# Transformer layer with self-attention, cross-attention and a top-two mixture-of-experts feed-forward

A Trainium2 kernel in raw Bass, and a series of changes to it. Each change is traced through the code, then its result is given.

The kernel runs self-attention, cross-attention, routing and feed-forward one after another, each with its own instruction stream per engine and explicit semaphores. In the attention parts, every PSUM bank that `fill` and `fetch` handle has a `full` and a `read` semaphore; `fill` and `fetch` wait on thresholds that `use` computes from the order of a bank's users. The feed-forward runs a shared expert in four pairs of token groups and, between pairs 1 and 2, sends 79 blocks of scattered rows through the routed experts. The sync engine loads blocks into a ring of four `xe` slots and stores results from four `ye` slots, counted by `xe_in` and `ye_out`. In the last two pairs VectorE also combines the gathered expert rows into `x2_all`, normalises each tile and lets the sync engine store it.

## The inputs

The reference program's inputs, by name, type and shape:

~~~text
x: float32 [16, 256, 256]
ctx_1024: float32 [16, 256, 256]
L0_attn_qkv_w: float32 [768, 256]
L0_attn_qkv_b: float32 [768]
L0_attn_proj_w: float32 [256, 256]
L0_attn_proj_b: float32 [256]
L0_xattn_Wq: float32 [256, 256]
L0_xattn_bq: float32 [256]
L0_xattn_Wk: float32 [256, 256]
L0_xattn_bk: float32 [256]
L0_xattn_Wv: float32 [256, 256]
L0_xattn_bv: float32 [256]
L0_ffn_gate_w: float32 [16, 256]
L0_ffn_w_gate_up: float32 [16, 256, 256]
L0_ffn_w_down: float32 [16, 128, 256]
L0_ffn_shared_w_gate: float32 [704, 256]
L0_ffn_shared_w_up: float32 [704, 256]
L0_ffn_shared_w_down: float32 [256, 704]
L0_ffn_shared_gate_w: float32 [1, 256]
~~~

## The kernel

This version passes the check below. Parts that the changes do not touch are left out, as marked.

~~~python
from contextlib import ExitStack
import numpy as np
import concourse.bass as bass
from concourse import mybir
P = 128
ALU = mybir.AluOpType
ACT = mybir.ActivationFunctionType
AX = mybir.AxisListType
F32 = mybir.dt.float32
F32R = mybir.dt.float32r
I32 = mybir.dt.int32
NB = 16
N = 256
D = 256
H = 16
HD = D // H
TT = N // P
KC = D // P
TILES = NB * TT
GH = 4
GROUPS = H // GH
HALF = H // 2
ROWS = 96
MROW = 96
RING = 8
EPS = 1e-5
E = 16
NR = E + 2
BLOCKS = 2 * NB * N // P + E - 1
LOG_P = P.bit_length() - 1
FF = 704
FC = -(-FF // P)
FF_PAD = FC * P
# ... lines 34 to 42 left out
    def least(self, k):
        return not self.static or self.n >= k
    def inside(self):
        return not self.static or 0 <= self.n < NB
# ... lines 47 to 50 left out
    def use(self, step, name):
        mine = [u for u in self.users if u[1] == self.bank[name]]
        at = [u[0] for u in mine].index(name) + 1
        upto = step.n if step.static else self.loop0
        before = sum(0 <= i + u[2] < self.count for i in range(self.first, upto) for u in mine)
        if step.static:
            return before + sum(0 <= step.n + u[2] < self.count for u in mine[:at])
        return 2 * len(mine) * step.turn + (before + (step.c - self.loop0) * len(mine) + at)
# ... lines 59 to 74 left out
def self_attention(nc, a, heads_dram, stacks_dram, ident, expert_rows):
# ... lines 76 to 78 left out
    with ExitStack() as ctx:
        def sb(name, shape, dt=F32):
            return ctx.enter_context(nc.sbuf_tensor(name, [P] + shape, dt))
        def sem(name):
            return ctx.enter_context(nc.semaphore(name))
# ... lines 84 to 105 left out
        def psum(name):
            return ctx.enter_context(nc.psum_tensor(name, [P, 512], F32))
# ... lines 108 to 210 left out
            def fill(i, name):
                before = use(i, name) - 1
                if not isinstance(before, int) or before > 0:
                    pe.wait_ge(read[BANK[name]], before)
            def turn(i, name, src):
                for o in range(2):
                    for n in range(2):
                        last = pe.transpose(ps_g[BANK[name]][:, (o * 2 + n) * P:(o * 2 + n + 1) * P], src(o, n), ident[:, :])
                last.then_inc(full[BANK[name]], 1)
# ... lines 220 to 237 left out
            def outputs(b, g):
                pe.wait_ge(exp_done, H * b.n + GH * (g + 1))
                if g == 0:
                    pe.wait_ge(v_aug_done, b.n + 1)
                if b.least(1) or g >= 2:
                    pe.wait_ge(o_read, GROUPS * b.n + g - 1)
                for t in range(TT):
                    for j in range(GH):
                        h = GH * g + j
                        last = pe.matmul(ps_o[g % 2][32 * j:32 * j + 32, 0:N], v_aug[b.par][:, t, h, :],
                                         probs[:, h % RING, t, :], start=(t == 0), stop=(t == TT - 1))
                last.then_inc(pv_done, 1)
# ... lines 250 to 357 left out
        def _(dve):
# ... lines 359 to 389 left out
            def fetch(i, name):
                dve.wait_ge(full[BANK[name]], use(i, name))
                return ps_g[BANK[name]]
            def lo_of(i, name, hl, hi_done, b):
                dve.wait_ge(hi_done, b.n + 1)
                bank = fetch(i, name)
                dve.tensor_tensor(hl[:, 1], bank.rearrange("p (c t) -> p c t", c=KC), hl[:, 0].bitcast(F32),
                                  ALU.subtract).then_inc(read[BANK[name]], 1)
# ... lines 398 to 403 left out
            def step(i):
                p, s, t, x = i + 1, i, i - 1, i - 2
                for n in range(H):
                    if s.inside():
# ... lines 408 to 414 left out
                        dve.tensor_reduce(neg_m[c][:, :, n % HALF], ps_s[n % 2].rearrange("p (t k) -> p t k", t=TT),
                                          AX.X, ALU.max, negate=True).then_inc(max_done, 1)
                    if n == 1 and p.inside():
                        rope(i, 0, p)
# ... lines 419 to 440 left out
            def step(i):
                p, s, t, x = i + 1, i, i - 1, i - 2
                if p.inside():
                    pool.wait_ge(x_hi, p.n + 1)
                    pool.tensor_tensor(x_hl[:, 1], xT[p.par][:], x_hl[:, 0].bitcast(F32), ALU.subtract).then_inc(x_lo, 1)
                if s.inside():
                    if s.least(2):
                        pool.wait_ge(pv_done, GROUPS * s.n - GROUPS)
                    pool.wait_ge(read[BANK["V"]], use(i - 1, "V"))
                    if s.static and s.n < 2:
                        pool.wait_ge(zeroed, 2)
                    apart(pool, met_pool)
                    pool.tensor_copy(v_aug[s.par][:, :, :, 0:HD],
                                     v_st.rearrange("p t (h d) -> p t h d", d=HD)).then_inc(v_aug_done, 1)
                if p.inside():
                    for tile in range(TT):
                        pool.wait_ge(read[BANK[f"QK{tile}"]], use(i, f"QK{tile}"))
                        pool.tensor_tensor(t1[:, tile], t1[:, tile], t2[:, tile], ALU.add).then_inc(rope_b, 1)
                        pool.wait_ge(rope_b, TT * p.n + tile + 1)
                        if p.static and p.n == 0:
                            pool.wait_ge(bias_step, 2 * tile + 2)
                        pool.tensor_tensor(t1[:, tile], t1[:, tile], roped_b[:, tile], ALU.add).then_inc(roped, 1)
            pipe.steps(pool, step)
def cross_attention(nc, a, heads_dram, x2_all, x2T_hl, logits, ident):
# ... lines 465 to 468 left out
    with ExitStack() as ctx:
        def sb(name, shape, dt=F32):
            return ctx.enter_context(nc.sbuf_tensor(name, [P] + shape, dt))
        def sem(name):
            return ctx.enter_context(nc.semaphore(name))
        w_pj = sb("w_pj", [2, KC, D], F32R)
        w_xq = sb("w_xq", [2, KC, D], F32R)
        w_xk = sb("w_xk", [2, KC, D], F32R)
        w_xv = sb("w_xv", [2, KC, D], F32R)
        w_rt = sb("w_rt", [2, KC, P], F32R)
        w_raw = sb("x_w_raw", [4 * KC * D + KC * P])
        pj_b = sb("pj_b", [D])
        xv_b = sb("xv_b", [D])
        xq_b = sb("xq_b", [KC])
        xk_b = sb("xk_b", [KC])
        minus_half = sb("minus_half", [TT])
        heads = [sb(f"heads{p}", [TT, HD + 1, HD]) for p in range(2)]
        cT = [sb(f"cT{p}", [KC, N]) for p in range(2)]
        xr = [sb(f"xr{p}", [TT, D]) for p in range(2)]
        c_hl = sb("c_hl", [2, KC, N], F32R)
# ... lines 489 to 510 left out
        ps = [ctx.enter_context(nc.psum_tensor(f"ps_x{g}", [P, 512], F32)) for g in range(8)]
# ... lines 512 to 559 left out
        def _(sp):
# ... lines 561 to 564 left out
            def load(b):
# ... lines 566 to 569 left out
                for t in range(TT):
                    sp.dma_start(heads[b.par][:, t], one(heads_in_dram, b, "o r d w -> r (o d) w")[t * P:(t + 1) * P, 0:HD + 1]
                                 ).then_inc(heads_in[b.par], 16)
                sp.dma_start(cT[b.par][:], cT_dram[:, :, bass.ds(b.n * N, N)]).then_inc(cT_in[b.par], 16)
                sp.dma_start(xr[b.par][:], one(x_dram, b, "o p t d -> p (o t) d")).then_inc(xr_in[b.par], 16)
            def step(i):
                b = i - 1
                if i.static and i.n == 0:
                    load(i)
                if (i + 1).inside():
                    load(i + 1)
                if b.inside():
                    sp.wait_ge(x2_done, TT * b.n + TT)
                    sp.dma_start(x2_all[:, bass.ds(b.n * TT, TT), :], x2[:]).then_inc(x2_out, 16)
                    sp.wait_ge(read[bank["X2T"]], use(i, "X2T"))
                    for part in range(2):
                        sp.dma_start(x2T_hl[part].rearrange("(c p) t -> p c t", p=P)[:, :, bass.ds(b.n * N, N)],
                                     x2_hl[:, part].bitcast(F32)).then_inc(x2T_out, 16)
            pipe.steps(sp, step, 2)
            sp.wait_ge(x2_out, 16 * NB)
            sp.wait_ge(x2T_out, 32 * NB)
        @block.tensor
        def _(pe):
            def fill(i, name):
                before = use(i, name) - 1
                if not isinstance(before, int) or before > 0:
                    pe.wait_ge(read[bank[name]], before)
                return ps[bank[name]]
            def turn(i, name, out, src):
                for o in range(2):
                    for n in range(2):
                        last = pe.transpose(out[:, (o * 2 + n) * P:(o * 2 + n + 1) * P], src(o, n), ident[:, :])
                last.then_inc(full[bank[name]], 1)
            def halves(i, name, out, width, lhs, rhs):
                for q in range(2):
                    last = product(pe, out[:, q * width:(q + 1) * width], lambda l, c: lhs(l, c, q), lambda r, c: rhs(r, c))
                last.then_inc(full[bank[name]], 1)
            def part(m, q):
                return slice(q * P, (q + 1) * P)
            pe.wait_ge(weights_lo, len(staged))
            def step(i):
                s, b, r = i, i - 1, i - 2
                if s.inside():
                    out = fill(i, "AT")
                    pe.wait_ge(att_done, s.n + 1)
                    turn(i, "AT", out, lambda o, m: att[:, m, o * P:(o + 1) * P])
                if b.inside():
                    out = fill(i, "S2")
                    pe.wait_ge(xk_lo, b.n + 1)
                    pe.wait_ge(xq_lo, b.n + 1)
                    halves(i, "S2", out, N, lambda l, c, q: xq_hl[:, l, c, q * P:(q + 1) * P], lambda r, c: xk_hl[:, r, c, :])
                if s.inside():
                    out = fill(i, "PJ")
                    pe.wait_ge(read[bank["AT"]], use(i, "AT"))
                    halves(i, "PJ", out, D, lambda l, c, q: att_hl[:, l, c, q * P:(q + 1) * P], lambda r, c: w_pj[:, r, c, :])
                if b.inside():
# ... lines 626 to 639 left out
                            last = pe.matmul(out[:, q * D:(q + 1) * D], p2T[:, k, q * P:(q + 1) * P], xv[:, k, :],
                                             start=(k == 0), stop=(k == TT - 1))
                    last.then_inc(full[bank["PV2"]], 1)
                if s.inside():
                    out = fill(i, "X1T")
                    pe.wait_ge(x1_done, TT * s.n + TT)
                    turn(i, "X1T", out, lambda o, m: x1[s.par][:, m, o * P:(o + 1) * P])
                    out = fill(i, "XV")
                    halves(i, "XV", out, D, lambda l, c, q: c_hl[:, l, c, q * P:(q + 1) * P], lambda r, c: w_xv[:, r, c, :])
                if r.inside():
                    out = fill(i, "LG")
                    pe.wait_ge(read[bank["X2T"]], use(i - 1, "X2T"))
                    halves(i, "LG", out, P, lambda l, c, q: x2_hl[:, l, c, q * P:(q + 1) * P], lambda r, c: w_rt[:, r, c, :])
                if s.inside():
                    out = fill(i, "XQ")
                    pe.wait_ge(read[bank["X1T"]], use(i, "X1T"))
                    halves(i, "XQ", out, N, lambda l, c, q: w_xq[:, l, c, q * P:(q + 1) * P], lambda r, c: x1_hl[:, r, c, :])
                if b.inside():
                    out = fill(i, "X2T")
                    pe.wait_ge(x2_done, TT * b.n + TT)
                    turn(i, "X2T", out, lambda o, m: x2[:, m, o * P:(o + 1) * P])
            pipe.steps(pe, step)
        @block.scalar
        def _(act):
# ... lines 664 to 666 left out
            act.wait_ge(consts, 2)
            def fetch(i, name):
                act.wait_ge(full[bank[name]], use(i, name))
                return ps[bank[name]]
            def hi_of(i, name, dst, done):
                act.copy(dst[:, 0], fetch(i, name).rearrange("p (c t) -> p c t", c=KC)).then_inc(done, 1)
            def context_hi(b):
                act.wait_ge(cT_in[b.par], 16 * (b.turn + b.c // 2 + 1))
                act.copy(c_hl[:, 0], cT[b.par][:]).then_inc(c_hi, 1)
            def step(i):
# ... lines 677 to 684 left out
                if b.inside():
# ... lines 686 to 694 left out
                    if b.least(1):
                        act.wait_ge(full[bank["PV2"]], use(i - 1, "PV2"))
                    act.copy(p2T[:], fetch(i, "P2T").rearrange("p (k q) -> p k q", k=TT)).then_inc(read[bank["P2T"]], 1)
                if s.inside():
                    if s.least(1):
# ... lines 700 to 715 left out
                if b.inside():
                    if b.least(1):
                        act.wait_ge(x2T_out, 32 * b.n)
                        act.wait_ge(full[bank["LG"]], use(i, "LG"))
                    hi_of(i, "X2T", x2_hl, x2_hi)
            pipe.steps(act, step)
        @block.vector
        def _(dve):
            dve.memset(minus_half[:], -0.5).then_inc(consts, 1)
            dve.wait_ge(tables_in, 4 * 16)
            dve.tensor_scalar(xq_b[:], xq_b[:], float(D) ** -0.5, None, ALU.mult).then_inc(consts, 1)
            for n, (_, dst, raw) in enumerate(staged):
                dve.wait_ge(weights_hi, n + 1)
                dve.tensor_tensor(dst[:, 1], raw, dst[:, 0].bitcast(F32), ALU.subtract).then_inc(weights_lo, 1)
            def fetch(i, name):
                dve.wait_ge(full[bank[name]], use(i, name))
                return ps[bank[name]]
            def lo_of(i, name, hl, hi_done, b):
                dve.wait_ge(hi_done, b.n + 1)
                out = fetch(i, name)
                dve.tensor_tensor(hl[:, 1], out.rearrange("p (c t) -> p c t", c=KC), hl[:, 0].bitcast(F32),
                                  ALU.subtract).then_inc(read[bank[name]], 1)
# ... lines 738 to 752 left out
            def heads_normed(b):
                dve.wait_ge(heads_in[b.par], 16 * TT * (b.turn + b.c // 2 + 1))
                dve.reciprocal(rec[:], heads[b.par][:, :, HD, :]).then_inc(rec_done, 1)
                dve.wait_ge(rec_done, b.n + 1)
                if b.least(1):
                    dve.wait_ge(full[bank["AT"]], use(b - 1, "AT"))
                for t in range(TT):
                    last = dve.tensor_tensor(att[:, t].rearrange("p (d w) -> p d w", w=HD), heads[b.par][:, t, 0:HD, :],
                                             rec[:, t].unsqueeze(1).broadcast_to([P, HD, HD]), ALU.mult)
                last.then_inc(att_done, 1)
            def step(i):
                s, b, r = i, i - 1, i - 2
                if i.static and i.n == 0:
                    heads_normed(i)
                if s.inside():
                    lo_of(i, "AT", att_hl, att_hi, s)
                if b.inside():
                    if b.least(1):
                        dve.wait_ge(read[bank["S2"]], use(i - 1, "S2"))
                    dve.tensor_reduce(neg_m2[:], fetch(i, "S2").rearrange("p (t k) -> p t k", t=TT), AX.X, ALU.max,
                                      negate=True).then_inc(max2_done, 1)
                if s.inside():
                    dve.wait_ge(xb_done, s.n + 1)
                    dve.tensor_tensor(x1[s.par][:], fetch(i, "PJ").rearrange("p (t d) -> p t d", t=TT), xb[:],
                                      ALU.add).then_inc(read[bank["PJ"]], 1)
                    dve.wait_ge(read[bank["PJ"]], use(i, "PJ"))
# ... lines 779 to 793 left out
                                                        scalar=rec2[:, q:q + 1], in1=x1[b.par][:, q, :],
                                                        op0=ALU.mult, op1=ALU.add)
                    last.then_inc(read[bank["PV2"]], 1)
                    dve.wait_ge(read[bank["PV2"]], use(i, "PV2"))
                    norm_stats(1, x2, b)
                if s.inside():
                    lo_of(i, "X1T", x1_hl, x1_hi, s)
                    dve.tensor_tensor(xv[:], fetch(i, "XV").rearrange("p (t d) -> p t d", t=TT),
                                      xv_b[:].unsqueeze(1).broadcast_to([P, TT, D]), ALU.add).then_inc(read[bank["XV"]], 1)
                if r.inside():
                    dve.tensor_copy(logits[:, bass.ds(r.n * TT, TT), :],
                                    fetch(i, "LG")[:, 0:TT * P].rearrange("p (t e) -> p t e", t=TT)[:, :, 0:NR]).then_inc(read[bank["LG"]], 1)
                if b.inside():
                    norm_apply(1, x2, b, x2_done)
                if (i + 1).inside() and s.inside():
                    heads_normed(i + 1)
                if s.inside():
                    dve.wait_ge(read[bank["XQ"]], use(i, "XQ"))
                    dve.tensor_copy(xq_hl[:, 0], xq_f[:]).then_inc(xq_hi, 1)
                    dve.wait_ge(xq_hi, s.n + 1)
                    dve.tensor_tensor(xq_hl[:, 1], xq_f[:], xq_hl[:, 0].bitcast(F32), ALU.subtract).then_inc(xq_lo, 1)
# ... lines 815 to 818 left out
        def _(pool):
            def norm_root(which, b):
# ... lines 821 to 823 left out
                apart(pool, met_pool)
                pool.tensor_scalar(var_e[:, which], mv[:, which, :, 1], EPS, None, ALU.add).then_inc(var_done[which], 1)
                pool.wait_ge(var_done[which], b.n + 1)
                pool.tensor_tensor(rstd[:, which], var_e[:, which], minus_half[:], ALU.pow).then_inc(rstd_done[which], 1)
            def step(i):
                s, b = i, i - 1
                if s.inside():
                    pool.wait_ge(c_hi, s.n + 1)
                    pool.tensor_tensor(c_hl[:, 1], cT[s.par][:], c_hl[:, 0].bitcast(F32), ALU.subtract).then_inc(c_lo, 1)
                    pool.wait_ge(xr_in[s.par], 16 * (s.turn + s.c // 2 + 1))
                    if s.least(1):
                        pool.wait_ge(read[bank["PJ"]], use(i - 1, "PJ"))
                    pool.tensor_tensor(xb[:], xr[s.par][:], pj_b[:].unsqueeze(1).broadcast_to([P, TT, D]), ALU.add).then_inc(xb_done, 1)
                    norm_root(0, s)
                if b.inside():
                    norm_root(1, b)
                if s.inside():
                    pool.wait_ge(xk_hi, s.n + 1)
                    pool.tensor_tensor(xk_hl[:, 1], xk_f[:], xk_hl[:, 0].bitcast(F32), ALU.subtract).then_inc(xk_lo, 1)
# ... lines 843 to 845 left out
def routing(nc, a, logits, w_gu, w_dn, w_sgu, w_sdn, pos, block_expert, w_top, w_shared):
    RAWS = 2
    with ExitStack() as ctx:
        def sb(name, shape, dt=F32):
            return ctx.enter_context(nc.sbuf_tensor(name, [P] + shape, dt))
        def sem(name):
            return ctx.enter_context(nc.semaphore(name))
# ... lines 853 to 875 left out
        ps_before = ctx.enter_context(nc.psum_tensor("ps_before", [P, TILES, E], F32))
        ps_total = ctx.enter_context(nc.psum_tensor("ps_total", [P, TILES, E], F32))
# ... lines 878 to 935 left out
        def _(dve):
# ... lines 937 to 966 left out
            dve.wait_ge(exps_done, 2)
            dve.tensor_scalar(top1[:], gap_exp[:], 1.0, None, ALU.add).then_inc(routed, 1)
            dve.tensor_scalar(top2[:], gate_exp[:], 1.0, None, ALU.add).then_inc(routed, 1)
            dve.wait_ge(routed, 13)
            dve.reciprocal(w_top[:, 0], top1[:]).then_inc(routed, 1)
# ... lines 972 to 988 left out
            dve.wait_ge(routed, n)
            dve.tensor_scalar(count_i[:], count_i[:], P - 1, None, ALU.add).then_inc(routed, 1)
            dve.wait_ge(routed, n + 1)
            dve.tensor_scalar(count_i[:], count_i[:], LOG_P, None, ALU.logical_shift_right).then_inc(routed, 1)
            dve.wait_ge(routed, n + 2)
            dve.tensor_copy(room[:], count_i[:]).then_inc(routed, 1)
# ... lines 995 to 1004 left out
            dve.tensor_tensor(before[:], end[at][:].unsqueeze(1).broadcast_to([P, BLOCKS, E]),
                              blocks[:].unsqueeze(2).broadcast_to([P, BLOCKS, E]), ALU.is_le).then_inc(routed, 1)
            dve.tensor_tensor(room[:], end[at][:], room[:], ALU.subtract).then_inc(routed, 1)
            dve.wait_ge(routed, n + 2)
            dve.tensor_reduce(ended[:], before[:], AX.X, ALU.add).then_inc(routed, 1)
            dve.tensor_scalar(room[:], room[:], float(P), None, ALU.mult).then_inc(routed, 1)
            dve.wait_ge(routed, n + 4)
            dve.tensor_scalar(block_expert[:], ended[:], float(E - 1), None, ALU.min).then_inc(routed, 1)
            dve.tensor_tensor(rows[:], rows[:], room[:].unsqueeze(1).broadcast_to([P, TILES, E]), ALU.add).then_inc(routed, 1)
            dve.wait_ge(routed, n + 6)
# ... lines 1015 to 1018 left out
                dve.wait_ge(routed, n + 8 + 2 * k)
                dve.tensor_copy(pos[:, k], (top1, top2)[k][:])
def feed_forward(nc, a, x2_all, x2T_hl, w_gu, w_dn, w_sgu, w_sdn, pos, block_expert, w_top, w_shared, xs, ys, out, ident):
    GROUP = 512
    GT = GROUP // P
    GROUPS_ALL = TILES // GT
    CHUNKS = 2 * FC
    PAIR_TILES = TILES // 2
    RING4 = 4
    BY = 8
    with ExitStack() as ctx:
        def sb(name, shape, dt=F32):
            return ctx.enter_context(nc.sbuf_tensor(name, [P] + shape, dt))
        def sem(name):
            return ctx.enter_context(nc.semaphore(name))
        xg = [sb(f"xg{p}", [2, KC, GROUP], F32R) for p in range(2)]
        hid = [sb(f"hid{p}", [GROUP]) for p in range(2)]
        hid_hl = [sb(f"hid_hl{p}", [2, GROUP], F32R) for p in range(2)]
        rows = [sb(f"rows{p}", [2, D]) for p in range(RING4)]
# ... lines 1038 to 1049 left out
        ps = [ctx.enter_context(nc.psum_tensor(f"ps_f{g}", [P, 512], F32)) for g in range(8)]
# ... lines 1051 to 1086 left out
        half_set = sem("half_set")
        met_dve = sem("h_met_dve")
        met_pool = sem("h_met_pool")
        xT_dram = x2T_hl.rearrange("q (c p) t -> p q c t", p=P)
        out_dram = out.rearrange("(t p) d -> p t d", p=P)
        xs_dram = xs.rearrange("(k p) d -> k p d", p=P)
        ys_dram = ys.rearrange("(k p) d -> k p d", p=P)
        def tile(t):
            return x2_all[:, bass.ds(t, 1), :].rearrange("p o d -> p (o d)")
        def expert_steps(eng, body, ahead=0, before=None):
            start = 3 + RING4
            turns = (BLOCKS - start) // BY - ahead
            def run(turn, steps):
                if before:
                    before(turn, steps)
                for c in steps:
                    body(Step(turn, c, BY))
            run(0, range(start))
            with eng.Fori(0, turns) as j:
                run(j, range(start, start + BY))
            run(0, range(start + BY * turns, BLOCKS + 3 + ahead))
        def there(k):
            return not k.static or 0 <= k.n < BLOCKS
        def uses(k):
            return BY // RING4 * k.turn + k.c // RING4 + 1
        block = ctx.enter_context(nc.Block())
        @block.sync
        def _(sp):
            def load_group(g, parity):
                for part in range(2):
                    sp.dma_start(xg[parity][:, part].bitcast(F32), xT_dram[:, part, :, bass.ds(g * GROUP, GROUP)]
                                 ).then_inc(xg_in[parity], 16)
            def load_pair(j):
                for parity in range(2):
                    sp.wait_ge(up_full, CHUNKS * j + FC * (parity + 1))
                    load_group(2 * j + 2 + parity, parity)
            for g in range(2):
                load_group(g, g)
            with sp.Fori(0, 2) as j:
                load_pair(j)
            for p in range(RING4):
                sp.wait_ge(scattered[p], 32 * TILES // RING4)
            def load_block(k):
                if k.least(RING4):
                    sp.wait_ge(xeT_full, k.n - RING4 + 1)
                sp.dma_start(xe[k.c % RING4][:], xs_dram[bass.ds(k.n, 1)].rearrange("o p d -> p (o d)")
                             ).then_inc(xe_in[k.c % RING4], 16)
            def step(k):
                if k.static and k.n == 0:
                    for b in range(RING4 - 1):
                        load_block(Step(0, b, BY))
                if there(k + 3):
                    load_block(k + 3)
                y = k - 4
                if there(y) and y.least(0):
                    sp.wait_ge(ye_done, y.n + 1)
                    sp.dma_start(ys_dram[bass.ds(y.n, 1)].rearrange("o p d -> p (o d)"), ye[y.c % RING4][:]
                                 ).then_inc(ye_out[y.c % RING4], 16)
            expert_steps(sp, step, 1)
            def store(t):
                sp.wait_ge(normed, t + 1)
                sp.dma_start(out_dram[:, bass.ds(t, 1), :].rearrange("p o d -> p (o d)"), tile(t)).then_inc(out_done, 16)
            load_pair(2)
            with sp.Fori(0, TILES) as t:
                store(t)
            sp.wait_ge(out_done, 16 * TILES)
        @block.tensor
        def _(pe):
            def hidden(j, c):
# ... lines 1156 to 1161 left out
                product(pe, ps_gate[c % 2][:, :], lambda l, k: w_sgu[:, l, k, f * P:(f + 1) * P],
                        lambda r, k: xg[g][:, r, k, :]).then_inc(gate_full, 1)
                if c >= 2 or not isinstance(j, int):
                    pe.wait_ge(hid_done, n - 1)
                product(pe, ps_up[c % 2][:, :], lambda l, k: w_sgu[:, l, k, FF_PAD + f * P:FF_PAD + (f + 1) * P],
                        lambda r, k: xg[g][:, r, k, :]).then_inc(up_full, 1)
            def down(j, c):
                g, f = c // FC, c % FC
                if f == 0 and (g > 0 or not isinstance(j, int)):
                    pe.wait_ge(y_read, GT * (2 * j + g))
                pe.wait_ge(hid_lo, CHUNKS * j + c + 1)
                for q in range(GT):
# ... lines 1174 to 1178 left out
            def pair(j):
                for c in range(CHUNKS):
                    hidden(j, c)
                    if c > 0:
                        down(j, c - 1)
                down(j, CHUNKS - 1)
            pair(0)
            with pe.Fori(0, 1) as j:
                pair(j + 1)
            pe.wait_ge(hid_done, 2 * CHUNKS)
            pe.wait_ge(y_read, 2 * 2 * GT)
            expert = {}
            def load_experts(turn, steps):
                expert.clear()
                c0, c1 = max(steps[0] - 3, 0), min(steps[-1], BLOCKS)
                _, values = nc.values_load_multi_w_load_instructions(
                    block_expert[0:1, bass.ds(BY * turn + c0, c1 - c0)], engines=[mybir.EngineType.PE], min_val=0, max_val=E - 1)
                expert.update(zip(range(c0, c1), values))
            def step(k):
                b = k - 1
                if there(k):
                    pe.wait_ge(xe_in[k.c % RING4], 16 * uses(k))
                    if k.least(2):
                        pe.wait_ge(xeT_lo, k.n - 1)
                    for c in range(KC):
                        last = pe.transpose(ps_xeT[k.c % 2][:, c * P:(c + 1) * P], xe[k.c % RING4][:, c * P:(c + 1) * P], ident[:, :])
                    last.then_inc(xeT_full, 1)
                if b.least(0) and there(b):
                    e = expert[b.c]
                    pe.wait_ge(xeT_lo, b.n + 1)
                    if b.least(2):
                        pe.wait_ge(he_done, b.n - 1)
                    product(pe, ps_gu[b.c % 2][:, 0:D], lambda l, c: xeT_hl[b.c % 2][:, l, c, :],
                            lambda r, c: w_gu[:, bass.ds(e, 1), r, c, :].rearrange("p o n -> p (o n)")).then_inc(gu_full, 1)
                b = k - 2
                if b.least(0) and there(b):
                    pe.wait_ge(he_done, b.n + 1)
                    if b.least(2):
                        pe.wait_ge(heT_lo, b.n - 1)
                    pe.transpose(ps_heT[b.c % 2][:, 0:P], he[b.c % 2][:, :], ident[:, :]).then_inc(heT_full, 1)
                b = k - 3
                if b.least(0) and there(b):
                    e = expert[b.c]
                    pe.wait_ge(heT_lo, b.n + 1)
                    if b.least(2):
                        pe.wait_ge(ye_done, b.n - 1)
                    product(pe, ps_ye[b.c % 2][:, 0:D], lambda l, c: heT_hl[b.c % 2][:, l, :],
                            lambda r, c: w_dn[:, bass.ds(e, 1), r, :].rearrange("p o n -> p (o n)"), 1).then_inc(ye_full, 1)
            expert_steps(pe, step, before=load_experts)
            pe.wait_ge(heT_lo, BLOCKS)
            pe.wait_ge(ye_done, BLOCKS)
            with pe.Fori(0, 2) as j:
                pair(j + 2)
        @block.scalar
        def _(act):
            def chunk(j, c):
                n = CHUNKS * j + c
                act.wait_ge(gate_full, n + 1)
                if c >= 2 or not isinstance(j, int):
                    act.wait_ge(hid_lo, n - 1)
                act.activation(hid[c % 2][:], ps_gate[c % 2][:, :], ACT.Silu).then_inc(silu_done, 1)
                act.wait_ge(hid_done, n + 1)
                if c >= 2 or not isinstance(j, int):
                    act.wait_ge(up_full, n)
                act.copy(hid_hl[c % 2][:, 0], hid[c % 2][:]).then_inc(hid_hi, 1)
            def pair(j):
                for c in range(CHUNKS):
                    chunk(j, c)
# ... lines 1247 to 1249 left out
            def step(k):
                if there(k):
                    act.wait_ge(xeT_full, k.n + 1)
                    if k.least(2):
                        act.wait_ge(gu_full, k.n - 1)
                    act.copy(xeT_hl[k.c % 2][:, 0], ps_xeT[k.c % 2][:, 0:D].rearrange("p (c t) -> p c t", c=KC)).then_inc(xeT_hi, 1)
                b = k - 1
                if b.least(0) and there(b):
                    act.wait_ge(gu_full, b.n + 1)
                    if b.least(2):
                        act.wait_ge(heT_full, b.n - 1)
                    act.activation(he[b.c % 2][:], ps_gu[b.c % 2][:, 0:P], ACT.Silu).then_inc(he_silu, 1)
                b = k - 2
                if b.least(0) and there(b):
                    act.wait_ge(heT_full, b.n + 1)
                    if b.least(2):
                        act.wait_ge(ye_full, b.n - 1)
                    act.copy(heT_hl[b.c % 2][:, 0], ps_heT[b.c % 2][:, 0:P]).then_inc(heT_hi, 1)
# ... lines 1268 to 1271 left out
        def _(dve):
            def chunk(j, c):
                n = CHUNKS * j + c
                dve.wait_ge(silu_done, n + 1)
                dve.wait_ge(up_full, n + 1)
                dve.tensor_tensor(hid[c % 2][:], hid[c % 2][:], ps_up[c % 2][:, :], ALU.mult).then_inc(hid_done, 1)
                dve.wait_ge(hid_hi, n + 1)
                dve.tensor_tensor(hid_hl[c % 2][:, 1], hid[c % 2][:], hid_hl[c % 2][:, 0].bitcast(F32), ALU.subtract).then_inc(hid_lo, 1)
            def outputs(j, g):
                dve.wait_ge(y_full, 2 * j + g + 1)
                dve.wait_ge(row_copied, GT * (2 * j + g + 1))
                for q in range(GT):
                    t = GT * (2 * j + g) + q
                    dve.scalar_tensor_tensor(out=tile(t), in0=ps_y[q][:, 0:D],
                                             scalar=w_shared[:, bass.ds(t, 1)], in1=tile(t), op0=ALU.mult,
                                             op1=ALU.add).then_inc(y_read, 1)
            def combine(j, c):
                t = PAIR_TILES * j + c
                v = tile(t)
                dve.wait_ge(gathered[c % RING4], 32 * (PAIR_TILES // RING4 * j + c // RING4) + 32)
                dve.scalar_tensor_tensor(out=v, in0=moved[c % RING4][:, 0], scalar=w_top[:, 0, bass.ds(t, 1)], in1=v, op0=ALU.mult,
                                         op1=ALU.add).then_inc(added, 1)
                dve.wait_ge(added, t + 1)
                dve.scalar_tensor_tensor(out=v, in0=moved[c % RING4][:, 1], scalar=w_top[:, 1, bass.ds(t, 1)], in1=v, op0=ALU.mult,
                                         op1=ALU.add).then_inc(summed, 1)
                dve.wait_ge(summed, t + 1)
                apart(dve, met_dve)
                dve.bn_stats(stats[c % 2][:], v).then_inc(stats_done, 1)
                dve.wait_ge(stats_done, t + 1)
                apart(dve, met_dve)
                dve.bn_aggr(mv[c % 2][:], stats[c % 2][:]).then_inc(mv_done, 1)
            def norm(j, c):
                t = PAIR_TILES * j + c
                dve.wait_ge(mv_done, t + 1)
                dve.wait_ge(rstd_done, t + 1)
                dve.tensor_scalar(tile(t), tile(t), mv[c % 2][:, 0:1], rstd[c % 2][:], ALU.subtract, ALU.mult).then_inc(normed, 1)
            def pair(j, finish=None):
                for c in range(CHUNKS):
                    chunk(j, c)
                    if c == FC:
                        outputs(j, 0)
                        if finish is not None:
                            dve.wait_ge(y_read, GT * (2 * j + 1))
                    if finish is not None:
                        combine(finish, c)
                        if c > 0:
                            norm(finish, c - 1)
                outputs(j, 1)
                if finish is not None:
                    dve.wait_ge(y_read, GT * (2 * j + 2))
                    for c in range(CHUNKS, PAIR_TILES):
                        combine(finish, c)
                        norm(finish, c - 1)
                    norm(finish, PAIR_TILES - 1)
            pair(0)
            with dve.Fori(0, 1) as j:
                pair(j + 1)
            def step(k):
                if there(k):
                    dve.wait_ge(xeT_hi, k.n + 1)
                    dve.tensor_tensor(xeT_hl[k.c % 2][:, 1], ps_xeT[k.c % 2][:, 0:D].rearrange("p (c t) -> p c t", c=KC),
                                      xeT_hl[k.c % 2][:, 0].bitcast(F32), ALU.subtract).then_inc(xeT_lo, 1)
                b = k - 1
                if b.least(0) and there(b):
                    dve.wait_ge(he_silu, b.n + 1)
                    dve.tensor_tensor(he[b.c % 2][:], he[b.c % 2][:], ps_gu[b.c % 2][:, P:2 * P], ALU.mult).then_inc(he_done, 1)
                b = k - 2
                if b.least(0) and there(b):
                    dve.wait_ge(heT_hi, b.n + 1)
                    dve.tensor_tensor(heT_hl[b.c % 2][:, 1], ps_heT[b.c % 2][:, 0:P], heT_hl[b.c % 2][:, 0].bitcast(F32),
                                      ALU.subtract).then_inc(heT_lo, 1)
                b = k - 3
                if b.least(0) and there(b):
                    dve.wait_ge(ye_full, b.n + 1)
                    if b.least(RING4):
                        dve.wait_ge(ye_out[b.c % RING4], 16 * uses(b) - 16)
                    dve.tensor_copy(ye[b.c % RING4][:], ps_ye[b.c % 2][:, 0:D]).then_inc(ye_done, 1)
# ... lines 1349 to 1352 left out
        def _(pool):
            pool.memset(minus_half[:], -0.5).then_inc(half_set, 1)
            pool.wait_ge(half_set, 1)
            def scatter(j, c):
# ... lines 1357 to 1359 left out
                apart(pool, met_pool)
                pool.tensor_copy(where[c][:], pos[:, :, bass.ds(t, 1)].rearrange("p k o -> p (k o)")).then_inc(where_set, 1)
                pool.tensor_copy(moved[c][:, 0], tile(t)).then_inc(row_copied, 1)
                pool.wait_ge(where_set, t + 1)
                pool.wait_ge(row_copied, t + 1)
                apart(pool, met_pool)
                for k in range(2):
                    pool.indirect_dma_start(out=xs, out_offset=bass.IndirectOffsetOnAxis(ap=where[c][:, k:k + 1], axis=0),
                                            in_=moved[c][:, 0], in_offset=None).then_inc(scattered[c], 16)
            for c in range(RING4):
                scatter(0, c)
# ... lines 1371 to 1373 left out
            for p in range(RING4):
                pool.wait_ge(ye_out[p], 16 * ((BLOCKS - p + RING4 - 1) // RING4))
            def gather(j, c):
                t = RING4 * j + c
                if not isinstance(j, int):
                    pool.wait_ge(summed, t - RING4 + 1)
                apart(pool, met_pool)
                pool.tensor_copy(where[c][:], pos[:, :, bass.ds(t, 1)].rearrange("p k o -> p (k o)")).then_inc(where_set, 1)
                pool.wait_ge(where_set, TILES + t + 1)
                apart(pool, met_pool)
# ... lines 1384 to 1387 left out
            def root(j, c):
                t = RING4 * j + c
                pool.wait_ge(mv_done, t + 1)
                apart(pool, met_pool)
                pool.tensor_scalar(var_e[c % 2][:], mv[c % 2][:, 1:2], EPS, None, ALU.add).then_inc(var_done, 1)
                pool.wait_ge(var_done, t + 1)
                pool.tensor_tensor(rstd[c % 2][:], var_e[c % 2][:], minus_half[:], ALU.pow).then_inc(rstd_done, 1)
# ... lines 1395 to 1402 left out
def layer(nc, a, out):
    def dram(name, shape):
        return nc.dram_tensor(name, shape, F32, kind="Internal").ap()
# ... lines 1406 to 1410 left out
    with ExitStack() as ctx:
        def sb(name, shape, dt=F32):
            return ctx.enter_context(nc.sbuf_tensor(name, [P] + shape, dt))
# ... lines 1414 to 1428 left out
def host_arrays(v):
    f = {k: np.ascontiguousarray(x) for k, x in v.items()}
    out = {
# ... lines 1432 to 1436 left out
        "projT": np.ascontiguousarray(f["L0_attn_proj_w"].T.reshape(HD, HD, D).transpose(1, 0, 2).reshape(D, D)),
        "proj_b": f["L0_attn_proj_b"],
        "WqT": np.ascontiguousarray(f["L0_xattn_Wq"].T),
        "WkT": np.ascontiguousarray(f["L0_xattn_Wk"].T),
        "WvT": np.ascontiguousarray(f["L0_xattn_Wv"].T),
        "bq2": np.ascontiguousarray(f["L0_xattn_bq"].reshape(KC, P).T),
        "bk2": np.ascontiguousarray(f["L0_xattn_bk"].reshape(KC, P).T),
        "bv": f["L0_xattn_bv"],
        "routerT": np.ascontiguousarray(np.concatenate(
            [f["L0_ffn_gate_w"], f["L0_ffn_shared_gate_w"], np.zeros((P - E - 1, D), np.float32)]).T),
    }
    inv = (1.0 / np.float32(10000.0) ** (np.arange(0, HD, 2, dtype=np.float32) / np.float32(HD))).astype(np.float32)
    angle = np.arange(N, dtype=np.float32)[:, None] * inv[None, :]
    angle = np.concatenate([angle, angle], axis=1)
    sign = np.where(np.arange(HD) < HD // 2, -1.0, 1.0).astype(np.float32)
    scale = np.array([HD ** -0.5, 1.0], np.float32)[None, :, None]
    out["cos"] = np.ascontiguousarray(np.cos(angle)[:, None, :] * scale)
    out["sin"] = np.ascontiguousarray((np.sin(angle) * sign)[:, None, :] * scale)
    out["shared_guT"] = np.zeros((D, 2, FF_PAD), np.float32)
# ... lines 1456 to 1463 left out
    out["falling"] = np.tile(np.arange(E, 0, -1, dtype=np.float32), (P, 1))
    out["blocks"] = np.tile(np.arange(BLOCKS, dtype=np.float32), (P, 1))
    out["ident"] = np.eye(P, dtype=np.float32)
    return out
def kernel(**inputs):
# ... lines 1469 to 1472 left out
    a = {k[3:]: nc.dram_tensor(k, v.shape, mybir.dt.from_np(v.dtype), kind="ExternalInput").ap() for k, v in arrays.items()}
    out = nc.dram_tensor("out", (NB, N, D), F32, kind="ExternalOutput").ap()
# ... lines 1475 to 1477 left out
~~~

## The check

Each version is built for the chip and then run in the instruction-level simulator with its race detector on. The run must end, and the outputs must be finite and agree with the reference within bounds. A version can fail by a data race (a PSUM bank conflict among them), a semaphore race, a deadlock, NaN or inf, wrong values, a read of memory that it has not written, or a refusal by the build. The simulator fills memory that was never written with NaN and refuses most reads of bytes that still belong to an earlier tile.

## Change 1, to the kernel above

This one passes the check and is taken as given; a later change starts from it.

~~~diff
--- before.py
+++ after.py
@@ -475,8 +475,8 @@
         w_xq = sb("w_xq", [2, KC, D], F32R)
         w_xk = sb("w_xk", [2, KC, D], F32R)
         w_xv = sb("w_xv", [2, KC, D], F32R)
-        w_rt = sb("w_rt", [2, KC, P], F32R)
-        w_raw = sb("x_w_raw", [4 * KC * D + KC * P])
+        w_rt = sb("w_rt", [2, KC, NR], F32R)
+        w_raw = sb("x_w_raw", [4 * KC * D + KC * NR])
         pj_b = sb("pj_b", [D])
         xv_b = sb("xv_b", [D])
         xq_b = sb("xq_b", [KC])
@@ -613,6 +613,10 @@
                     out = fill(i, "AT")
                     pe.wait_ge(att_done, s.n + 1)
                     turn(i, "AT", out, lambda o, m: att[:, m, o * P:(o + 1) * P])
+                if r.inside():
+                    out = fill(i, "LG")
+                    pe.wait_ge(read[bank["X2T"]], use(i - 1, "X2T"))
+                    halves(i, "LG", out, NR, lambda l, c, q: x2_hl[:, l, c, q * P:(q + 1) * P], lambda r, c: w_rt[:, r, c, :])
                 if b.inside():
                     out = fill(i, "S2")
                     pe.wait_ge(xk_lo, b.n + 1)
@@ -646,11 +650,6 @@
                     turn(i, "X1T", out, lambda o, m: x1[s.par][:, m, o * P:(o + 1) * P])
                     out = fill(i, "XV")
                     halves(i, "XV", out, D, lambda l, c, q: c_hl[:, l, c, q * P:(q + 1) * P], lambda r, c: w_xv[:, r, c, :])
-                if r.inside():
-                    out = fill(i, "LG")
-                    pe.wait_ge(read[bank["X2T"]], use(i - 1, "X2T"))
-                    halves(i, "LG", out, P, lambda l, c, q: x2_hl[:, l, c, q * P:(q + 1) * P], lambda r, c: w_rt[:, r, c, :])
-                if s.inside():
                     out = fill(i, "XQ")
                     pe.wait_ge(read[bank["X1T"]], use(i, "X1T"))
                     halves(i, "XQ", out, N, lambda l, c, q: w_xq[:, l, c, q * P:(q + 1) * P], lambda r, c: x1_hl[:, r, c, :])
@@ -766,6 +765,9 @@
                     heads_normed(i)
                 if s.inside():
                     lo_of(i, "AT", att_hl, att_hi, s)
+                if r.inside():
+                    dve.tensor_copy(logits[:, bass.ds(r.n * TT, TT), :],
+                                    fetch(i, "LG")[:, 0:TT * NR].rearrange("p (t e) -> p t e", t=TT)).then_inc(read[bank["LG"]], 1)
                 if b.inside():
                     if b.least(1):
                         dve.wait_ge(read[bank["S2"]], use(i - 1, "S2"))
@@ -800,9 +802,6 @@
                     lo_of(i, "X1T", x1_hl, x1_hi, s)
                     dve.tensor_tensor(xv[:], fetch(i, "XV").rearrange("p (t d) -> p t d", t=TT),
                                       xv_b[:].unsqueeze(1).broadcast_to([P, TT, D]), ALU.add).then_inc(read[bank["XV"]], 1)
-                if r.inside():
-                    dve.tensor_copy(logits[:, bass.ds(r.n * TT, TT), :],
-                                    fetch(i, "LG")[:, 0:TT * P].rearrange("p (t e) -> p t e", t=TT)[:, :, 0:NR]).then_inc(read[bank["LG"]], 1)
                 if b.inside():
                     norm_apply(1, x2, b, x2_done)
                 if (i + 1).inside() and s.inside():
@@ -1443,7 +1442,7 @@
         "bk2": np.ascontiguousarray(f["L0_xattn_bk"].reshape(KC, P).T),
         "bv": f["L0_xattn_bv"],
         "routerT": np.ascontiguousarray(np.concatenate(
-            [f["L0_ffn_gate_w"], f["L0_ffn_shared_gate_w"], np.zeros((P - E - 1, D), np.float32)]).T),
+            [f["L0_ffn_gate_w"], f["L0_ffn_shared_gate_w"], f["L0_ffn_shared_gate_w"]]).T),
     }
     inv = (1.0 / np.float32(10000.0) ** (np.arange(0, HD, 2, dtype=np.float32) / np.float32(HD))).astype(np.float32)
     angle = np.arange(N, dtype=np.float32)[:, None] * inv[None, :]
~~~

## Change 2, on top of change 1

~~~diff
--- before.py
+++ after.py
@@ -1024,7 +1024,6 @@
     CHUNKS = 2 * FC
     PAIR_TILES = TILES // 2
     RING4 = 4
-    BY = 8
     with ExitStack() as ctx:
         def sb(name, shape, dt=F32):
             return ctx.enter_context(nc.sbuf_tensor(name, [P] + shape, dt))
@@ -1092,22 +1091,20 @@
         ys_dram = ys.rearrange("(k p) d -> k p d", p=P)
         def tile(t):
             return x2_all[:, bass.ds(t, 1), :].rearrange("p o d -> p (o d)")
-        def expert_steps(eng, body, ahead=0, before=None):
+        def expert_steps(eng, body, ahead=0):
             start = 3 + RING4
-            turns = (BLOCKS - start) // BY - ahead
-            def run(turn, steps):
-                if before:
-                    before(turn, steps)
-                for c in steps:
-                    body(Step(turn, c, BY))
-            run(0, range(start))
+            turns = (BLOCKS - start) // RING4 - ahead
+            for k in range(start):
+                body(Step(0, k, RING4))
             with eng.Fori(0, turns) as j:
-                run(j, range(start, start + BY))
-            run(0, range(start + BY * turns, BLOCKS + 3 + ahead))
+                for c in range(start, start + RING4):
+                    body(Step(j, c, RING4))
+            for k in range(start + RING4 * turns, BLOCKS + 3 + ahead):
+                body(Step(0, k, RING4))
         def there(k):
             return not k.static or 0 <= k.n < BLOCKS
         def uses(k):
-            return BY // RING4 * k.turn + k.c // RING4 + 1
+            return k.turn + k.c // RING4 + 1
         block = ctx.enter_context(nc.Block())
         @block.sync
         def _(sp):
@@ -1133,7 +1130,7 @@
             def step(k):
                 if k.static and k.n == 0:
                     for b in range(RING4 - 1):
-                        load_block(Step(0, b, BY))
+                        load_block(Step(0, b, RING4))
                 if there(k + 3):
                     load_block(k + 3)
                 y = k - 4
@@ -1186,13 +1183,6 @@
                 pair(j + 1)
             pe.wait_ge(hid_done, 2 * CHUNKS)
             pe.wait_ge(y_read, 2 * 2 * GT)
-            expert = {}
-            def load_experts(turn, steps):
-                expert.clear()
-                c0, c1 = max(steps[0] - 3, 0), min(steps[-1], BLOCKS)
-                _, values = nc.values_load_multi_w_load_instructions(
-                    block_expert[0:1, bass.ds(BY * turn + c0, c1 - c0)], engines=[mybir.EngineType.PE], min_val=0, max_val=E - 1)
-                expert.update(zip(range(c0, c1), values))
             def step(k):
                 b = k - 1
                 if there(k):
@@ -1203,7 +1193,7 @@
                         last = pe.transpose(ps_xeT[k.c % 2][:, c * P:(c + 1) * P], xe[k.c % RING4][:, c * P:(c + 1) * P], ident[:, :])
                     last.then_inc(xeT_full, 1)
                 if b.least(0) and there(b):
-                    e = expert[b.c]
+                    e = pe.value_load(block_expert[0:1, bass.ds(b.n, 1)], min_val=0, max_val=E - 1)
                     pe.wait_ge(xeT_lo, b.n + 1)
                     if b.least(2):
                         pe.wait_ge(he_done, b.n - 1)
@@ -1217,13 +1207,13 @@
                     pe.transpose(ps_heT[b.c % 2][:, 0:P], he[b.c % 2][:, :], ident[:, :]).then_inc(heT_full, 1)
                 b = k - 3
                 if b.least(0) and there(b):
-                    e = expert[b.c]
+                    e = pe.value_load(block_expert[0:1, bass.ds(b.n, 1)], min_val=0, max_val=E - 1)
                     pe.wait_ge(heT_lo, b.n + 1)
                     if b.least(2):
                         pe.wait_ge(ye_done, b.n - 1)
                     product(pe, ps_ye[b.c % 2][:, 0:D], lambda l, c: heT_hl[b.c % 2][:, l, :],
                             lambda r, c: w_dn[:, bass.ds(e, 1), r, :].rearrange("p o n -> p (o n)"), 1).then_inc(ye_full, 1)
-            expert_steps(pe, step, before=load_experts)
+            expert_steps(pe, step)
             pe.wait_ge(heT_lo, BLOCKS)
             pe.wait_ge(ye_done, BLOCKS)
             with pe.Fori(0, 2) as j:
@@ -1309,8 +1299,6 @@
                     chunk(j, c)
                     if c == FC:
                         outputs(j, 0)
-                        if finish is not None:
-                            dve.wait_ge(y_read, GT * (2 * j + 1))
                     if finish is not None:
                         combine(finish, c)
                         if c > 0:
~~~

The change unrolls the expert loop by RING4 instead of BY, loads each expert index with value_load where it is used, and drops one y_read wait in pair. Two things are to be checked: whether combine's reads of tiles written by outputs(j, 0) stay ordered by other waits, and whether uses and the turns formula match RING4 steps per turn on every engine.

VectorE's `pair(0)` and `pair(j + 1)` carry no `finish`, so the 32 combines, 16 per `finish`, fall to pairs 2 and 3 with values 0 and 1. `outputs(3, 0)` writes tiles 24 to 27 at c = 6. Next come `combine(1, 6)` and `combine(1, 7)` on tiles 22 and 23; tile 24 is first read at c = 8. Before that, `dve.wait_ge(added, t + 1)` waits for an instruction queued behind the four writes. The Trainium skill's page "VectorE: DVE Perf Modes" reports that a semaphore or one intervening Vector op removes a stale same-engine read; VectorE's queue is strict FIFO, so the wait on that later instruction covers the writes. In pair 2, `outputs(2, 0)` writes tiles 16 to 19 while `combine(0, c)` stays within 0 to 15.

With 79 blocks and start 7, `turns` is 18, and 17 for the sync engine. PE walks steps 0 to 78 and a tail 79 to 81. The sync engine's tail is 75 to 82, so k + 3 and k - 4 both end at block 78. A turn is four steps, one transfer per slot, so `k.turn + k.c // RING4 + 1` equals block // 4 + 1.

Verdict: it passes the check.

Result: the version passed the check.

## Change 3, to the kernel above

~~~diff
--- before.py
+++ after.py
@@ -1126,23 +1126,18 @@
                 load_pair(j)
             for p in range(RING4):
                 sp.wait_ge(scattered[p], 32 * TILES // RING4)
-            def load_block(k):
-                if k.least(RING4):
-                    sp.wait_ge(xeT_full, k.n - RING4 + 1)
-                sp.dma_start(xe[k.c % RING4][:], xs_dram[bass.ds(k.n, 1)].rearrange("o p d -> p (o d)")
-                             ).then_inc(xe_in[k.c % RING4], 16)
             def step(k):
-                if k.static and k.n == 0:
-                    for b in range(RING4 - 1):
-                        load_block(Step(0, b, BY))
-                if there(k + 3):
-                    load_block(k + 3)
-                y = k - 4
+                if there(k):
+                    if k.least(RING4):
+                        sp.wait_ge(xeT_full, k.n - RING4 + 1)
+                    sp.dma_start(xe[k.c % RING4][:], xs_dram[bass.ds(k.n, 1)].rearrange("o p d -> p (o d)")
+                                 ).then_inc(xe_in[k.c % RING4], 16)
+                y = k - 3
                 if there(y) and y.least(0):
                     sp.wait_ge(ye_done, y.n + 1)
                     sp.dma_start(ys_dram[bass.ds(y.n, 1)].rearrange("o p d -> p (o d)"), ye[y.c % RING4][:]
                                  ).then_inc(ye_out[y.c % RING4], 16)
-            expert_steps(sp, step, 1)
+            expert_steps(sp, step)
             def store(t):
                 sp.wait_ge(normed, t + 1)
                 sp.dma_start(out_dram[:, bass.ds(t, 1), :].rearrange("p o d -> p (o d)"), tile(t)).then_inc(out_done, 16)
~~~

The change makes the sync engine load block k in step k instead of three steps ahead, and store ye three steps behind instead of four, with no extra step. Two things are to be checked: whether the waits on xeT_full and ye_done can always be met by loads already issued, and whether the steps of expert_steps load and store each of the BLOCKS blocks exactly once.

Load k waits `sp.wait_ge(xeT_full, k.n - RING4 + 1)`, that is, for the transposes of block k - 4. PE makes these first in its step k - 4, and they need loads only up to block k - 4, issued four sync steps earlier. The same wait keeps the slot from being overwritten early. The store in step k takes block k - 3 and waits for its `ye_done`. That comes from PE's `b = k - 3` product in step k, whose transposes need block k; the load of k stands above the store. VectorE's copy into `ye` waits through `ye_out` for block k - 7, stored in step k - 4. No wait names a transfer still to be issued.

BLOCKS is 79 and `start` is 7, so `turns` is 72 // 8 = 9: steps 0 to 6, 7 to 78, and a tail 79 to 81. `there(k)` admits loads 0 to 78 and rejects the tail. Stores run from block 0 at step 3 to block 78 at step 81. The four slots receive 20, 20, 20 and 19 stores, exactly what GpSimd's `ye_out` waits ask for.

Verdict: it passes the check.

Result: the version passed the check.

## Change 4, on top of change 2

~~~diff
--- before.py
+++ after.py
@@ -1099,7 +1099,7 @@
             with eng.Fori(0, turns) as j:
                 for c in range(start, start + RING4):
                     body(Step(j, c, RING4))
-            for k in range(start + RING4 * turns, BLOCKS + 3 + ahead):
+            for k in range(start + RING4 * turns, BLOCKS + 3):
                 body(Step(0, k, RING4))
         def there(k):
             return not k.static or 0 <= k.n < BLOCKS
@@ -1299,6 +1299,8 @@
                     chunk(j, c)
                     if c == FC:
                         outputs(j, 0)
+                        if finish is not None:
+                            dve.wait_ge(y_read, GT * (2 * j + 1))
                     if finish is not None:
                         combine(finish, c)
                         if c > 0:
~~~

The change ends the tail of expert_steps at BLOCKS + 3 whatever ahead is, and puts back a y_read wait after outputs(j, 0). Two things are to be checked: whether the sync engine's steps, with y = k - 4, still store every block that the ye_out waits count, and whether the y_read threshold is reached by the outputs issued before it.

The sync engine calls `expert_steps(sp, step, 1)`. With 79 blocks, `start` 7 and 17 turns, its loop ends at step 74, and the tail is now `range(75, 82)`. The store takes `y = k - 4`, so step 81 stores block 77 and no step stores block 78. That block belongs to slot 2. Blocks 2, 6, ..., 78 are 20 stores, and GpSimd waits for 16 * ((79 - 2 + 3) // 4) = 320 on `ye_out[2]`; 19 stores give 304.

GpSimd stays there, above every `gather`. In pair 2, the first with a `finish`, VectorE finishes chunk 0, bringing `hid_lo` to 25, and then waits in `combine(0, 0)` for `gathered[0]`. PE's `down(2, 1)` needs `hid_lo` at 26. The sync engine has gone on to `load_pair(2)` and waits for `up_full` at 24 + 6 = 30, while PE has added only 27. Nothing left in any stream can raise `ye_out[2]`.

The restored `y_read` threshold in pair 2 is 4 * 5 = 20, which five `outputs` calls would supply; VectorE stops before reaching it. The run cannot end.

Verdict: it deadlocks.

Result: the version deadlocked.

~~~text
DeadlockException: Deadlock detected!
simulate(): machine quiescent with 40 timeline(s) still parked — deadlock:
  core 0 I-4626: parked on SemWait { wait: SyncWait { sync_type: semaphore, id: 208, ant_name: Some("up_full"), wait_mode: sem_ge_imm, wait_value: Some(30), wait_reg: None }, receive_overhead_ns: 0 }
  core 0 I-6256: parked on DeviceAcquire { device: Engine { engine: PE, component: WAIT_STAGE }, role: OTHER, parts: DeviceParts { mask: 65535, mode: 0 } }
  core 0 I-6256: parked on SemWait { wait: SyncWait { sync_type: semaphore, id: 212, ant_name: Some("hid_lo"), wait_mode: sem_ge_reg, wait_value: None, wait_reg: Some("PE_tmp_6253") }, receive_overhead_ns: 29 }
  core 0 I-6257: parked on DeviceAcquire { device: Engine { engine: PE, component: WAIT_STAGE }, role: OTHER, parts: DeviceParts { mask: 65535, mode: 0 } }
[cut]
~~~
